# Reworked tail of the mixture phase: final layernorm batches, shared normalisation work, and the stores of the last slot tiles

A Trainium2 kernel in raw Bass, reviewed for correctness before it was run.

## The reference

~~~python
import numpy as np
import jax
import jax.numpy as jnp
def _softmax(x, axis=-1):
    return jax.nn.softmax(x, axis=axis)
def _gelu(x):
    return jax.nn.gelu(x, approximate=True)
def _silu(x):
    return jax.nn.silu(x)
def _sigmoid(x):
    return jax.nn.sigmoid(x)
def _layernorm(x, axis=-1, eps=1e-05):
    m = jnp.mean(x, axis=axis, keepdims=True)
    v = jnp.var(x, axis=axis, keepdims=True)
    return (x - m) / jnp.sqrt(v + eps)
def _scatter_add(tgt, idx, src, axis=0):
    return tgt.at[idx].add(src)
def _segment_sum(src, seg, n):
    return jax.ops.segment_sum(src, seg, n)
kernel_name = 'mk_seq_postln_d1_jaxref_r4_d1227e'
def setup_inputs(seed: int=0):
    np.random.seed(seed)
    _w = jnp.asarray
    def _L0_attn_setup():
        import jax, jax.numpy as jnp
        import numpy as np
        import math
        N_HEAD = 16
        N_EMBD = 512
        HEAD_DIM = 128
        N_LAYER = 24
        EPS = 1e-05
        def _get_alibi_slopes(n_heads):
            def pow2(n):
                start = 2 ** (-2 ** (-(math.log2(n) - 3)))
                return [start * start ** i for i in range(n)]
            if math.log2(n_heads).is_integer():
                return pow2(n_heads)
            c = 2 ** math.floor(math.log2(n_heads))
            s = pow2(c)
            extra = _get_alibi_slopes(2 * c)
            return s + extra[0::2][:n_heads - c]
        ALIBI_SLOPES = jnp.asarray(np.array(_get_alibi_slopes(N_HEAD), dtype=np.float32))
        def rmsnorm(x, w, eps=EPS):
            xf = x.astype(jnp.float32)
            out = xf * jax.lax.rsqrt(jnp.mean(xf * xf, axis=-1, keepdims=True) + eps)
            return (out * w.astype(jnp.float32)).astype(x.dtype)
        key = jax.random.key(seed)
        ks = jax.random.split(key, 8)
        B, T, C, H, D = (2, 512, N_EMBD, N_HEAD, HEAD_DIM)
        sc = 1.0 / math.sqrt(C)
        proj_std = 0.5 / math.sqrt(C) / math.sqrt(N_LAYER)
        return {'x': jax.random.normal(ks[0], (B, T, C), jnp.float32), 'Wq': jax.random.normal(ks[1], (C, H * D), jnp.float32) * sc, 'Wk': jax.random.normal(ks[2], (C, H * D), jnp.float32) * sc, 'Wv': jax.random.normal(ks[3], (C, H * D), jnp.float32) * sc, 'Wproj': jax.random.normal(ks[4], (H * D, C), jnp.float32) * proj_std, 'q_rms_w': jnp.ones((D,), jnp.float32), 'k_rms_w': jnp.ones((D,), jnp.float32), 'subln_w': jnp.ones((D,), jnp.float32)}
    _L0_attn_in = _L0_attn_setup()
    def _L0_ffn_setup():
        import jax, jax.numpy as jnp
        import numpy as np
        NUM_EXPERTS = 8
        TOP_K = 2
        key = jax.random.key(seed)
        k1, k2, k3, k4 = jax.random.split(key, 4)
        B, T, C, E, D = (4, 512, 512, NUM_EXPERTS, 512)
        scale = 0.02
        return {'x': jax.random.normal(k1, (B, T, C), dtype=jnp.float32), 'w_router': jax.random.normal(k2, (C, E), dtype=jnp.float32) * scale, 'w_fc': jax.random.normal(k3, (E, C, D), dtype=jnp.float32) * scale, 'w_proj': jax.random.normal(k4, (E, D, C), dtype=jnp.float32) * scale}
    _L0_ffn_in = _L0_ffn_setup()
    _d = {'L0_attn_x': _L0_attn_in['x'], 'L0_attn_Wq': _L0_attn_in['Wq'], 'L0_attn_Wk': _L0_attn_in['Wk'], 'L0_attn_Wv': _L0_attn_in['Wv'], 'L0_attn_Wproj': _L0_attn_in['Wproj'], 'L0_attn_q_rms_w': _L0_attn_in['q_rms_w'], 'L0_attn_k_rms_w': _L0_attn_in['k_rms_w'], 'L0_attn_subln_w': _L0_attn_in['subln_w'], 'L0_ffn_w_router': _L0_ffn_in['w_router'], 'L0_ffn_w_fc': _L0_ffn_in['w_fc'], 'L0_ffn_w_proj': _L0_ffn_in['w_proj']}
    _x0 = _d['L0_attn_x']
    _d['L0_attn_x'] = jax.random.normal(jax.random.fold_in(jax.random.key(seed), 1), (4, 512, 512), dtype=_x0.dtype)
    del _x0
    return _d
def reference(L0_attn_x, L0_attn_Wq, L0_attn_Wk, L0_attn_Wv, L0_attn_Wproj, L0_attn_q_rms_w, L0_attn_k_rms_w, L0_attn_subln_w, L0_ffn_w_router, L0_ffn_w_fc, L0_ffn_w_proj):
    def _L0_attn_ref(x, Wq, Wk, Wv, Wproj, q_rms_w, k_rms_w, subln_w):
        import jax, jax.numpy as jnp
        import numpy as np
        import math
        N_HEAD = 16
        N_EMBD = 512
        HEAD_DIM = 128
        N_LAYER = 24
        EPS = 1e-05
        def _get_alibi_slopes(n_heads):
            def pow2(n):
                start = 2 ** (-2 ** (-(math.log2(n) - 3)))
                return [start * start ** i for i in range(n)]
            if math.log2(n_heads).is_integer():
                return pow2(n_heads)
            c = 2 ** math.floor(math.log2(n_heads))
            s = pow2(c)
            extra = _get_alibi_slopes(2 * c)
            return s + extra[0::2][:n_heads - c]
        ALIBI_SLOPES = jnp.asarray(np.array(_get_alibi_slopes(N_HEAD), dtype=np.float32))
        def rmsnorm(x, w, eps=EPS):
            xf = x.astype(jnp.float32)
            out = xf * jax.lax.rsqrt(jnp.mean(xf * xf, axis=-1, keepdims=True) + eps)
            return (out * w.astype(jnp.float32)).astype(x.dtype)
        B, T, C = x.shape
        H, D = (N_HEAD, HEAD_DIM)
        q = (x @ Wq).reshape(B, T, H, D)
        k = (x @ Wk).reshape(B, T, H, D)
        v = (x @ Wv).reshape(B, T, H, D)
        q = rmsnorm(q, q_rms_w)
        k = rmsnorm(k, k_rms_w)
        idx = jnp.arange(T)
        dist = jnp.maximum(idx[:, None] - idx[None, :], 0).astype(jnp.float32)
        bias = -dist[None, :, :] * ALIBI_SLOPES[:, None, None]
        causal = idx[:, None] >= idx[None, :]
        scale = 1.0 / math.sqrt(D)
        scores = jnp.einsum('bthd,bshd->bhts', q, k) * scale + bias[None]
        scores = jnp.where(causal[None, None], scores, -jnp.inf)
        attn = jax.nn.softmax(scores, axis=-1)
        y = jnp.einsum('bhts,bshd->bhtd', attn, v)
        y = rmsnorm(y, subln_w)
        y = y.transpose(0, 2, 1, 3).reshape(B, T, H * D)
        return y @ Wproj
    def _L0_ffn_ref(x, w_router, w_fc, w_proj):
        import jax, jax.numpy as jnp
        import numpy as np
        NUM_EXPERTS = 8
        TOP_K = 2
        B, T, C = x.shape
        E = w_fc.shape[0]
        x_flat = x.reshape(-1, C)
        N = x_flat.shape[0]
        router_logits = x_flat @ w_router
        top_vals, top_idx = jax.lax.top_k(router_logits, TOP_K)
        probs = jax.nn.softmax(top_vals, axis=-1)
        rows = jnp.arange(N)[:, None]
        w_tok = jnp.zeros((N, E), dtype=x.dtype).at[rows, top_idx].add(probs)
        h = jnp.einsum('nc,ecd->ned', x_flat, w_fc)
        h = jnp.square(jax.nn.relu(h))
        y = jnp.einsum('ned,edc->nec', h, w_proj)
        out = jnp.einsum('nec,ne->nc', y, w_tok)
        return out.reshape(B, T, C)
    x = L0_attn_x
    x = _layernorm(x + _L0_attn_ref(x, L0_attn_Wq, L0_attn_Wk, L0_attn_Wv, L0_attn_Wproj, L0_attn_q_rms_w, L0_attn_k_rms_w, L0_attn_subln_w), axis=-1)
    x = _layernorm(x + _L0_ffn_ref(x, L0_ffn_w_router, L0_ffn_w_fc, L0_ffn_w_proj), axis=-1)
    return x
_drawn_inputs = setup_inputs
def setup_inputs(seed=0):
    import zlib
    import numpy as np
    out = dict(_drawn_inputs(seed))
    spreads = {'L0_attn_q_rms_w': (1.0, 0.2),
     'L0_attn_k_rms_w': (1.0, 0.2),
     'L0_attn_subln_w': (1.0, 0.2)}
    factors = {}
    for name, (base, spread) in spreads.items():
        noise = np.random.default_rng([zlib.crc32(name.encode()), seed]).standard_normal(out[name].shape)
        drawn = base * np.exp(spread * noise) if base else spread * noise
        out[name] = jnp.asarray(drawn.astype(out[name].dtype))
    for name, factor in factors.items():
        out[name] = (out[name] * factor).astype(out[name].dtype)
    return out
~~~

## The kernel before

This version passed the check below.

Parts that the change does not touch are left out, as marked.

~~~python
from contextlib import ExitStack
import numpy as np
import concourse.bass as bass
from concourse import mybir
dt = mybir.dt
F32, F32R = dt.float32, dt.float32r
ALU = mybir.AluOpType
ACT = mybir.ActivationFunctionType
AX = mybir.AxisListType
P = 128
B, T, C = 4, 512, 512
H, D = 16, 128
EPS = 1e-5
NT = B * T // P
TB = T // P
CT = C // P
HG = 4
NHG = H // HG
GW = HG * D
MASKED = 1e30
GROUP_SLOPE = 2.0 ** (-HG / 2)
E = 8
F = 512
FT = F // P
SLOT_TILES = 2 * NT + E - 1
REGION_TILES = NT + 1
SPARE_TILE = E * REGION_TILES
CLEAR_STEPS = NT - 3
CLEARED = SLOT_TILES // CLEAR_STEPS
EARLY_PADS = 3
WHOLE = 2.0 ** 23
HALF_TILE = (P - 1) / (2.0 * P)
WB = 24
RAW = 8
W_ROUNDS = NHG * CT
YB = 4
# ... lines 37 to 44 left out
def attention_phase(nc, sem, x_t, w_all, qk_w, consts, y_scratch, ident, w_raw, w_hi, w_lo, early_loaded, subln_d, subln, yn):
# ... lines 46 to 48 left out
    with ctx:
        def sb(name, shape, dtype=F32):
            return ctx.enter_context(nc.sbuf_tensor(name, shape, dtype))
# ... lines 52 to 80 left out
        def ps(name):
            return ctx.enter_context(nc.psum_tensor(name, [P, GW], F32))
# ... lines 83 to 111 left out
        FIRST = ((1, 0), (0, CT), (2, 0))
# ... lines 113 to 255 left out
        def _(pool):
            def rstd(ms, r, summed, ready, count):
                pool.wait_ge(summed, count)
                nc.gpsimd.tensor_tensor(r, ms, half[:, :], ALU.pow).then_inc(ready, 1)
            def rstd_y(count):
                rstd(y_ms, y_r, y_summed, y_rstd, count)
# ... lines 262 to 276 left out
        def _(dve):
# ... lines 278 to 282 left out
            def normalise(out, src, r, ready, count, done):
                dve.wait_ge(ready, count)
                nc.vector.tensor_tensor(heads(out), heads(src[:, :]),
                                        r.unsqueeze(2).to_broadcast([P, HG, D]), ALU.mult).then_inc(done, 1)
            def split_x(parity, count):
                dve.wait_ge(x_rounded, count)
                nc.vector.tensor_tensor(x_lo[:, parity, :], x_raw[:, parity, :], x_hi[:, parity, :],
                                        ALU.subtract).then_inc(x_ready, 1)
            def split_q(i, count):
                dve.wait_ge(q_rounded, count)
# ... lines 293 to 310 left out
            def split_first(s, m, at):
                for c in range(CT):
                    dve.wait_ge(w_rounded, s * CT + c + 1)
                    blk = w_block(0, m, c)
                    nc.vector.tensor_tensor(w_lo[:, blk, :], w_raw[:, at + c, :], w_hi[:, blk, :],
                                            ALU.subtract).then_inc(w_ready, 1)
            split_x(0, 1)
            split_first(0, *FIRST[0])
            split_first(1, *FIRST[1])
            dve.wait_ge(const_loaded, 64)
            nc.vector.tensor_tensor(q_scale[:, :], qkw[:, 0:1], qkw[:, 1:2], ALU.mult).then_inc(scale_set, 1)
            dve.wait_ge(scale_set, 1)
            nc.vector.tensor_scalar(q_scale[:, :], q_scale[:, :], -float(D) ** -0.5, None, ALU.mult)\
# ... lines 324 to 347 left out
            def body(hg, b, last):
                it = hg * B + b
                for i in range(TB):
# ... lines 351 to 383 left out
                    if i < 3:
                        dve.wait_ge(w_rounded, it * 3 + 3 * CT + i + 1)
                        blk = w_block((hg + 1) % 2, i, b)
                        nc.vector.tensor_tensor(
                            one(w_lo[:, bass.ds(blk, 1), :]), one(w_raw[:, bass.ds(raw_block(it, i), 1), :]),
                            one(w_hi[:, bass.ds(blk, 1), :]), ALU.subtract).then_inc(w_ready, 1)
            set_biases()
            with dve.Fori(0, NHG - 1) as hg:
# ... lines 392 to 513 left out
def mixture_phase(nc, sem, y_scratch, w_last, subln, early_loaded, wait_for_y, x_d, w_router, route_consts, w_experts,
# ... lines 515 to 518 left out
    with ctx:
        def sb(name, shape, dtype=F32):
            return ctx.enter_context(nc.sbuf_tensor(name, shape, dtype))
# ... lines 522 to 563 left out
        def ps(name):
            return ctx.enter_context(nc.psum_tensor(name, [P, C], F32))
# ... lines 566 to 591 left out
        LAST = NHG - 1
        def tile_of(tiles, t):
            return tiles[t] if isinstance(t, int) else rows_of(tiles[bass.ds(t, 1), :, :])
        def route_sync(sp):
            def load_y(t, b):
                src = y_tiles[t] if isinstance(t, int) else \
                    y_tiles[bass.ds(t, 1), :, :, :].rearrange("o p g c -> (o p) g c")
                sp.dma_start(y_raw[:, b, :, :], src).then_inc(y_loaded[b], 16)
# ... lines 600 to 609 left out
            def step(s, b, h):
# ... lines 611 to 615 left out
                if not before_step(s, 1) and not (isinstance(s, int) and s == NT - 1):
                    sp.wait_ge(summed, s)
                    sp.nop(nofuse=True)
                    load_x(s + 1, 1 - b)
                if s_between(s, 1, CLEAR_STEPS):
                    dst = y_slots[:, (s - 1) * CLEARED:s * CLEARED, :] if isinstance(s, int) else \
                        y_slots[:, bass.ds((s - 1) * CLEARED, CLEARED), :]
                    sp.dma_start(dst, zeros[:, :].unsqueeze(1).to_broadcast([P, CLEARED, C])).then_inc(y_cleared, 16)
            sp.wait_ge(set_up, 5)
            sp.dma_start(slots_g.rearrange("(p k) o -> p (k o)", p=P), zeros[:, 0:SPARE_TILE + 1]).then_inc(g_cleared, 16)
# ... lines 626 to 630 left out
        def route_scalar(act):
# ... lines 632 to 635 left out
            def keep_x1(t, b):
                act.wait_ge(x1_turned, t + 1)
                nc.scalar.activation(x1_t[:, :], x1_ps[:, :], ACT.Copy).then_inc(x1_t_ready, 1)
                out = x1[:, t, :] if isinstance(t, int) else one(x1[:, bass.ds(t, 1), :])
                nc.scalar.activation(out, x1_now[:, b, :], ACT.Copy).then_inc(x1_kept, 1)
            def second_weight(t, b):
                act.wait_ge(gap_ready, t + 1)
                act.wait_ge(gates_ready, t + 1)
                src = gap[:, t:t + 1] if isinstance(t, int) else gap[:, bass.ds(t, 1)]
                nc.scalar.activation(second[:, b:b + 1], src, ACT.Exp).then_inc(second_ready, 1)
            act.wait_ge(early_loaded, 32)
# ... lines 647 to 664 left out
        def route_gpsimd(pool):
# ... lines 666 to 670 left out
            def split_expert(m):
                pool.wait_ge(we_loaded[m], 32)
                for c in range(CT):
                    blk = expert_block(0) + m * CT + c
                    nc.gpsimd.tensor_tensor(w_lo[:, blk, :], w_raw[:, (1 - m) * CT + c, :], w_hi[:, blk, :],
                                            ALU.subtract).then_inc(we_split, 1)
            pool.wait_ge(y_turned, NHG)
            load_expert(0)
            pool.wait_ge(wp_ready, HG)
            load_expert(1)
            def inverse_std(t):
                pool.wait_ge(var_ready, t + 1)
                nc.gpsimd.tensor_tensor(var_eps[:, :], mean_var[:, 1:2], eps[:, :], ALU.add).then_inc(var_biased, 1)
                pool.wait_ge(var_biased, t + 1)
                nc.gpsimd.tensor_tensor(rstd[:, :], var_eps[:, :], half[:, :], ALU.pow).then_inc(rstd_ready, 1)
            def dispatch(t, b):
                pool.wait_ge(slots_ready, t + 1)
# ... lines 688 to 718 left out
        def route_vector(dve):
            def split_y(g, count):
                dve.wait_ge(yt_rounded, count)
                nc.vector.scalar_tensor_tensor(yt_lo[:, g, :], turn_ps[g][:, :], subln[:, 0:1],
                                               yt_hi[:, g, :], ALU.mult, ALU.subtract).then_inc(yt_ready, 1)
            def add_residual(t, b, loaded):
                dve.wait_ge(projected, t + 1)
# ... lines 726 to 732 left out
            def layernorm(t, b, sent):
# ... lines 734 to 739 left out
                nc.vector.tensor_scalar(x1_now[:, b, :], res[:, :], mean_var[:, 0:1], rstd[:, 0:1],
                                        ALU.subtract, ALU.mult).then_inc(x1_ready, 1)
            def choose(t):
                dve.wait_ge(routed, t + 1)
# ... lines 744 to 749 left out
                nc.vector.max_index(best_at[:, :], best[:, :], logits[:, :]).then_inc(best_placed, 1)
                out = gap[:, t:t + 1] if isinstance(t, int) else gap[:, bass.ds(t, 1)]
                nc.vector.tensor_tensor(out, best[:, 1:2], best[:, 0:1], ALU.subtract).then_inc(gap_ready, 1)
                dve.wait_ge(best_placed, t + 1)
                nc.vector.tensor_copy(choice[:, :], best_at[:, 0:2]).then_inc(chosen, 1)
# ... lines 755 to 760 left out
            def gates(t, b):
# ... lines 762 to 765 left out
                dve.wait_ge(first_share, t + 1)
                nc.vector.tensor_tensor(gate_now[:, b, 1:2], second[:, b:b + 1], gate_now[:, b, 0:1], ALU.mult)\
                    .then_inc(gates_ready, 1)
            def place(t, b, sent):
# ... lines 770 to 774 left out
                nc.vector.tensor_tensor(pick[:, :, :], taken[:, :, :],
                                        next_slot[:, :].unsqueeze(1).to_broadcast([P, 2, E]), ALU.mult)\
                    .then_inc(picked, 1)
                dve.wait_ge(picked, t + 1)
# ... lines 779 to 781 left out
                nc.vector.tensor_copy(slot_now[:, b, :], slot_f[:, :]).then_inc(slots_ready, 1)
                out = slot[:, t, :] if isinstance(t, int) else one(slot[:, bass.ds(t, 1), :])
                nc.vector.tensor_copy(out, slot_f[:, :])
                dve.wait_ge(run_ready, t + 2)
                out = run_at[:, t, :] if isinstance(t, int) else one(run_at[:, bass.ds(t, 1), :])
                nc.vector.tensor_copy(out, run[:, E - 2:E]).then_inc(run_noted, 1)
            def slot_tables():
# ... lines 789 to 798 left out
                then(nc.vector.tensor_tensor_scan(end_tile[:, :], ones[:, 0:E], n_tiles[:, :], 0.0,
                                                  ALU.mult, ALU.add))
                tile_numbers = tiles[:, :].rearrange("p (k e) -> p k e", e=E)
                then(nc.vector.tensor_tensor(past[:, :, :], tile_numbers,
                                             end_tile[:, :].unsqueeze(1).to_broadcast([P, SLOT_TILES, E]), ALU.is_ge))
                then(nc.vector.tensor_tensor(past_n[:, :, :], past[:, :, :],
                                             n_tiles[:, :].unsqueeze(1).to_broadcast([P, SLOT_TILES, E]), ALU.mult))
                nc.vector.tensor_reduce(owner_f[:, :], past[:, :, :], AX.X, ALU.add)
                then(nc.vector.tensor_reduce(start_f[:, :], past_n[:, :, :], AX.X, ALU.add))
                then(nc.vector.tensor_tensor(start_f[:, :], tile_numbers[:, :, 0], start_f[:, :], ALU.subtract))
                then(nc.vector.scalar_tensor_tensor(place_f[:, :], owner_f[:, :], float(REGION_TILES), start_f[:, :],
                                                    ALU.mult, ALU.add))
                nc.vector.tensor_scalar(from_tile[:, :], place_f[:, :], float(SPARE_TILE), None, ALU.min)
                nc.vector.tensor_scalar(owner[:, :], owner_f[:, :], float(E - 1), None, ALU.min)
# ... lines 813 to 823 left out
            for h in range(HG):
                dve.wait_ge(wp_rounded, h + 1)
                blk = proj_block(LAST * HG + h)
                nc.vector.tensor_tensor(w_lo[:, blk, :], w_raw[:, h, :], w_hi[:, blk, :],
                                        ALU.subtract).then_inc(wp_ready, 1)
            def step(s, b, h):
                turning = not (isinstance(s, int) and s == NT - 1)
# ... lines 831 to 842 left out
                if not before_step(s, 1):
                    layernorm(s - 1, 1 - b, None if before_step(s, 3) else 32 * h - 32 + 32 * b)
                if turning:
                    split_y(1, s * NHG + NHG + 2)
# ... lines 847 to 915 left out
            turn_x1(NT - 1, 1)
            route(NT - 1)
            rank(NT - 1)
        WT = CT + FT
        gs = sb("gs", [P, YB])
        beyond = sb("beyond", [P, 2 * NT, E - 1])
        shrink = sb("shrink", [P, E - 1])
        shift = sb("shift", [P, 2 * NT])
        place_y = sb("place_y", [P, 2 * NT])
        slot_y = sb("slot_y", [P, 2, NT], dt.uint32)
        negative = sb("negative", [P, P], F32R)
        due_f = sb("due_f", [P, NT, 2])
        due = sb("due", [P, 2, NT], dt.int32)
        xs, hid, yo = y_raw[:, 0, 0:2, :], y_raw[:, 0, 2:4, :], y_raw[:, 1, :, :]
        xt_hi, ht_hi = yt_hi[:, 0:2, :], yt_hi[:, 2:4, :]
        xt_lo, ht_lo = yt_lo[:, 0:2, :], yt_lo[:, 2:4, :]
        relu = x_nat[:, 0, :]
        end_stats = sb("stats3", [P, NT, 6])
        end_mean_var = sb("mean_var3", [P, NT, 2])
        end_var = sb("var_eps3", [P, NT])
        RB, GB = 4, 8
        END_BATCHES = ((0, GB), (GB, GB + RB), (GB + RB, NT))
        ACT_TILES = tuple(range(GB, NT, 2))
        end_half = sb("half3", [P, GB])
        minus_mean = sb("minus_mean", [P, NT])
        end_rstd = sb("rstd3", [P, NT])
        xt_ps, h_ps = turn_ps[0:2], turn_ps[2:4]
        ht_ps, ye_ps = [out_ps[0], x1_ps], [out_ps[1], router_ps]
        end_set_up = sem("e_set_up")
        table_done = sem("slot_step")
        slots_known = sem("slots_known")
        g_loaded = [sem(f"g_loaded{y}") for y in range(YB)]
        we_cast = sem("we_loaded")
        xs_loaded = [sem("xs_loaded0"), sem("xs_loaded1")]
        xs_turned, xt_rounded, xt_ready = sem("xs_turned"), sem("xt_rounded"), sem("xt_ready")
        up_done, relu_done, hid_ready = sem("up_done"), sem("relu_done"), sem("hid_ready")
        hid_turned, ht_rounded, ht_ready = sem("hid_turned"), sem("ht_rounded"), sem("ht_ready")
        down_done, yo_ready = sem("down_done"), sem("yo_ready")
        negative_set, x_rest, hid_rest = sem("negative_set"), sem("x_rest"), sem("hid_rest")
        yo_stored = [sem(f"yo_stored{y}") for y in range(YB)]
        second_gathered = [sem(f"second_gathered{t}") for t in range(GB)]
        first_gathered, end_stats_done = [sem("first_gathered0"), sem("first_gathered1")], sem("e_stats_done")
        end_var_ready, end_var_biased, end_rstd_ready = sem("e_var_ready"), sem("e_var_biased"), sem("e_rstd_ready")
        rows_summed = sem("rows_summed")
        mean_ready, fin_ready, fin_scaled = sem("mean_ready"), sem("fin_ready"), sem("fin_scaled")
        fin_stored = sem("fin_stored")
        g_slots = slots_g.rearrange("(k p) c -> k p c", p=P)
        y_slot = slots_y.rearrange("(k p) c -> k p c", p=P)
        out_tiles = out_d.rearrange("(t p) c -> t p c", p=P)
        LOOPED = (SLOT_TILES - 4) // YB
        ALONE = SLOT_TILES - 3
        def slot_steps(engine, slot_step):
            with engine.Fori(0, LOOPED) as quad:
                for y in range(YB):
                    slot_step(quad * YB + y, y % 2, quad * 2 + y // 2, y, quad)
            for k in range(YB * LOOPED, SLOT_TILES):
                slot_step(k, k % 2, k // 2, k % YB, k // YB)
        def alone(k):
            return isinstance(k, int) and k >= ALONE
        def more(k, ahead):
            return (k if isinstance(k, int) else YB * LOOPED - 1) + ahead < SLOT_TILES
        def slots_sync(sp):
            for y in range(YB):
                sp.nop(nofuse=True).then_inc(yo_stored[y], 16)
            def tile_at(k):
                return sp.value_load(from_tile[0:1, k:k + 1] if isinstance(k, int) else from_tile[0:1, bass.ds(k, 1)],
                                     min_val=0, max_val=SPARE_TILE)
            def load_rows(at, b):
                sp.dma_start(xs[:, b, :], rows_of(x_slots[bass.ds(at, 1), :, :])).then_inc(xs_loaded[b], 16)
            def load_gates(at, y):
                sp.dma_start(gs[:, y:y + 1], rows_of(g_slots[bass.ds(at, 1), :, :])).then_inc(g_loaded[y], 16)
            for b in range(2):
                sp.wait_ge(dispatched[b], 32 * (NT // 2))
            sp.wait_ge(tables_known, 1)
            for k in range(4):
                if k < EARLY_PADS:
                    sp.wait_ge(padded[k], 16)
                else:
                    sp.wait_ge(padded[EARLY_PADS], 16 * (E - EARLY_PADS + 1))
                at = tile_at(k)
                if k >= 2:
                    sp.wait_ge(xs_turned, k - 1)
                load_rows(at, k % 2)
                if k == 1:
                    for e in range(EARLY_PADS, E):
                        pad(sp, e)
            for b in range(2):
                sp.wait_ge(gates_sent[b], 32 * (NT // 2))
            for k in range(YB):
                load_gates(tile_at(k), k)
            def slot_step(k, b, h, y, q):
                if more(k, 4):
                    at = tile_at(k + 4)
                if more(k, 4):
                    sp.wait_ge(xs_turned, k + 3)
                    sp.nop(nofuse=True)
                    load_rows(at, b)
                sp.wait_ge(yo_ready, k + 1)
                sp.nop(nofuse=True)
                out = y_slot[k] if isinstance(k, int) else rows_of(y_slot[bass.ds(k, 1), :, :])
                sp.dma_start(out, yo[:, y, :]).then_inc(yo_stored[y], 16)
                if more(k, 4):
                    load_gates(at, y)
            sp.wait_ge(y_cleared, 16 * CLEAR_STEPS)
            slot_steps(sp, slot_step)
            for t in range(NT):
                if t in ACT_TILES:
                    sp.wait_ge(fin_scaled, (t - GB) // 2 + 1)
                else:
                    sp.wait_ge(fin_ready, t + 1 if t < GB else GB + (t - GB + 1) // 2)
                sp.dma_start(out_tiles[t], x1[:, t, :]).then_inc(fin_stored, 16)
            sp.wait_ge(fin_stored, 16 * NT)
        def slots_gpsimd(pool):
            def load_and_split(e, end):
                blk = expert_block(e)
                src = w_experts[e] if isinstance(e, int) else rows_of(w_experts[bass.ds(e, 1), :, :])
                if not (isinstance(e, int) and e == 1):
                    pool.dma_start(w_raw[:, :, :].rearrange("p s f -> p (s f)"), src).then_inc(raw_loaded, 16)
                if end is not None:
                    pool.wait_ge(down_done, end)
                    pool.nop(nofuse=True)
                hi = w_hi[:, blk:blk + WT, :] if isinstance(e, int) else w_hi[:, bass.ds(blk, WT), :]
                pool.dma_start(hi.rearrange("p s f -> p (s f)"), src).then_inc(we_cast, 16)
                pool.wait_ge(raw_loaded, 16 * e)
                pool.wait_ge(we_cast, 16 * e)
                for s in range(WT):
                    hi, lo = (w[:, blk + s, :] if isinstance(e, int) else one(w[:, bass.ds(blk + s, 1), :])
                              for w in (w_hi, w_lo))
                    nc.gpsimd.tensor_tensor(lo, w_raw[:, s, :], hi, ALU.subtract).then_inc(we_split, 1)
                pool.wait_ge(we_split, WT * e + WT)
            for b in range(2):
# ... lines 1047 to 1053 left out
            def rows_stored(j, t):
                end = pool.value_load(due[0:1, j, t:t + 1], min_val=1, max_val=SLOT_TILES)
                for y in range(YB):
                    pool.wait_ge(yo_stored[y], (end + (YB - 1 - y)) // YB * 16 + 16)
                pool.nop(nofuse=True)
            def gather(t, j, done):
                pool.indirect_dma_start(x1[:, t, :], None, slots_y,
                                        bass.IndirectOffsetOnAxis(ap=slot_y[:, j, t:t + 1], axis=0),
                                        compute_op=ALU.add).then_inc(done, 16)
            def end_inverse_std(first, last):
                pool.wait_ge(end_var_biased, last)
                nc.gpsimd.tensor_tensor(end_rstd[:, first:last], end_var[:, first:last], end_half[:, 0:last - first],
                                        ALU.pow).then_inc(end_rstd_ready, last - first)
            pool.wait_ge(slots_known, 2)
            pool.wait_ge(x1_kept, NT)
            pool.wait_ge(end_set_up, 1)
            for t in range(NT):
                rows_stored(0, t)
                gather(t, 0, first_gathered[t // GB])
            for t in range(NT):
                rows_stored(1, t)
                if t % GB == 0:
                    pool.wait_ge(first_gathered[t // GB], 16 * GB)
                if t >= GB:
                    pool.wait_ge(second_gathered[t - GB], 16)
                if t < GB:
                    gather(t, 1, second_gathered[t])
                else:
                    pool.indirect_dma_start(w_raw[:, t - GB, :], None, slots_y,
                                            bass.IndirectOffsetOnAxis(ap=slot_y[:, 1, t:t + 1], axis=0))\
                        .then_inc(second_gathered[t - GB], 16)
                if t == NT - 3:
                    end_inverse_std(*END_BATCHES[0])
            end_inverse_std(*END_BATCHES[1])
            end_inverse_std(*END_BATCHES[2])
        def slots_scalar(act):
            act.nop(nofuse=True).then_inc(hid_ready, 1)
            nc.scalar.activation(negative[:, :], ident[:, :], ACT.Copy, scale=-1.0).then_inc(negative_set, 1)
            def round_x(b, count):
                act.wait_ge(xs_turned, count)
                nc.scalar.activation(xt_hi[:, b, :], xt_ps[b][:, :], ACT.Copy).then_inc(xt_rounded, 1)
            def rectify(b, k):
                act.wait_ge(up_done, k + 1)
                act.wait_ge(hid_ready, k + 1)
                nc.scalar.activation(relu[:, :], h_ps[b][:, :], ACT.Relu).then_inc(relu_done, 1)
            round_x(0, 1)
            rectify(0, 0)
            round_x(1, 2)
            def slot_step(k, b, h, y, q):
                act.wait_ge(hid_turned, k + 1)
                nc.scalar.activation(ht_hi[:, b, :], ht_ps[b][:, :], ACT.Copy).then_inc(ht_rounded, 1)
                if alone(k):
                    act.wait_ge(hid_rest, k - ALONE + 1)
                    nc.scalar.activation(ht_lo[:, b, :], ht_ps[b][:, :], ACT.Copy).then_inc(ht_ready, 1)
                if more(k, 1):
                    rectify(1 - b, k + 1)
                    if alone(k):
                        act.wait_ge(relu_done, k + 2)
                        nc.scalar.activation(hid[:, 1 - b, :], relu[:, :], ACT.Square).then_inc(hid_ready, 1)
                if more(k, 2):
                    round_x(b, k + 3)
                    if alone(k):
                        act.wait_ge(x_rest, k - ALONE + 1)
                        nc.scalar.activation(xt_lo[:, b, :], xt_ps[b][:, :], ACT.Copy).then_inc(xt_ready, 1)
                act.wait_ge(down_done, k + 1)
                act.wait_ge(yo_stored[y], q * 16 + 16)
                act.wait_ge(g_loaded[y], q * 16 + 16)
                nc.scalar.activation(yo[:, y, :], ye_ps[b][:, :], ACT.Copy, scale=gs[:, y:y + 1]).then_inc(yo_ready, 1)
            slot_steps(act, slot_step)
            for t in ACT_TILES:
                act.wait_ge(mean_ready, t - GB + 1)
                nc.scalar.activation(x1[:, t, :], x1[:, t, :], ACT.Identity, scale=end_rstd[:, t:t + 1],
                                     bias=minus_mean[:, t:t + 1]).then_inc(fin_scaled, 1)
        def slots_vector(dve):
            steps = [0]
            def then(op):
                steps[0] += 1
                op.then_inc(table_done, 1)
                dve.wait_ge(table_done, steps[0])
            nc.vector.memset(end_half[:, :], -0.5).then_inc(end_set_up, 1)
            all_slots = slot[:, :, :].rearrange("p t j -> p (t j)")
            then(nc.vector.tensor_tensor(beyond[:, :, :], all_slots.unsqueeze(2).to_broadcast([P, 2 * NT, E - 1]),
                                         bases[:, 1:E].unsqueeze(1)
                                         .to_broadcast([P, 2 * NT, E - 1]), ALU.is_gt))
            then(nc.vector.tensor_scalar(shrink[:, :], n_tiles[:, 0:E - 1], -float(REGION_TILES), float(P),
                                         ALU.add, ALU.mult))
            then(nc.vector.tensor_tensor(beyond[:, :, :], beyond[:, :, :],
                                         shrink[:, :].unsqueeze(1).to_broadcast([P, 2 * NT, E - 1]), ALU.mult))
            then(nc.vector.tensor_reduce(shift[:, :], beyond[:, :, :], AX.X, ALU.add))
            then(nc.vector.tensor_tensor(place_y[:, :], all_slots, shift[:, :], ALU.add))
# ... lines 1144 to 1147 left out
            dve.wait_ge(run_noted, NT)
            then(nc.vector.tensor_scalar(due_f[:, :, :], run_at[:, :, :], 1.0 / P, HALF_TILE, ALU.mult, ALU.add))
            then(nc.vector.tensor_scalar(due_f[:, :, :], due_f[:, :, :], WHOLE, None, ALU.add))
            for j in range(2):
                then(nc.vector.tensor_scalar(due[:, j, :], due_f[:, :, j], WHOLE + (E - 2 + j) * REGION_TILES,
                                             end_tile[:, E - 3 + j:E - 2 + j], ALU.subtract, ALU.add))
            dve.nop(nofuse=True).then_inc(slots_known, 1)
            def split_x(b, count):
                dve.wait_ge(xt_rounded, count)
                nc.vector.tensor_tensor(xt_lo[:, b, :], xt_ps[b][:, :], xt_hi[:, b, :], ALU.subtract)\
                    .then_inc(xt_ready, 1)
            def square(b, count):
                dve.wait_ge(relu_done, count)
                nc.vector.tensor_tensor(hid[:, b, :], relu[:, :], relu[:, :], ALU.mult).then_inc(hid_ready, 1)
            split_x(0, 1)
            square(0, 1)
            split_x(1, 2)
            def slot_step(k, b, h, y, q):
                if alone(k):
                    return
                dve.wait_ge(ht_rounded, k + 1)
                nc.vector.tensor_tensor(ht_lo[:, b, :], ht_ps[b][:, :], ht_hi[:, b, :], ALU.subtract)\
                    .then_inc(ht_ready, 1)
                if more(k, 1):
                    square(1 - b, k + 2)
                if more(k, 2):
                    split_x(b, k + 3)
            slot_steps(dve, slot_step)
            def aggregate(t):
                dve.wait_ge(end_stats_done, t + 1)
                nc.vector.bn_aggr(end_mean_var[:, t, :], end_stats[:, t, :]).then_inc(end_var_ready, 1)
            def bias_variance(first, last):
                dve.wait_ge(end_var_ready, last)
                nc.vector.tensor_scalar(end_var[:, first:last], end_mean_var[:, first:last, 1], EPS, None, ALU.add)\
                    .then_inc(end_var_biased, last - first)
            def scale_mean(first, last):
                dve.wait_ge(end_rstd_ready, last)
                nc.vector.scalar_tensor_tensor(minus_mean[:, first:last], end_mean_var[:, first:last, 0], -1.0,
                                               end_rstd[:, first:last], ALU.mult, ALU.mult)\
                    .then_inc(mean_ready, last - first)
            def normalise_rows(tiles):
                for t in tiles:
                    nc.vector.tensor_scalar(x1[:, t, :], x1[:, t, :], end_mean_var[:, t, 0:1], end_rstd[:, t:t + 1],
                                            ALU.subtract, ALU.mult).then_inc(fin_ready, 1)
            for t in range(NT):
                if t == NT - 2:
                    dve.wait_ge(end_rstd_ready, GB)
                    normalise_rows(range(0, 4))
                if t == NT - 1:
                    normalise_rows(range(4, 6))
                dve.wait_ge(second_gathered[t % GB], 16 * (t // GB + 1))
                if t >= GB:
                    if t == GB:
                        dve.wait_ge(first_gathered[1], 16 * GB)
                    nc.vector.tensor_tensor(x1[:, t, :], x1[:, t, :], w_raw[:, t - GB, :], ALU.add)\
                        .then_inc(rows_summed, 1)
                    dve.wait_ge(rows_summed, t - GB + 1)
                nc.vector.bn_stats(end_stats[:, t, :], x1[:, t, :]).then_inc(end_stats_done, 1)
                if t >= 1:
                    aggregate(t - 1)
                for first, last in END_BATCHES:
                    if t == last:
                        bias_variance(first, last)
            aggregate(NT - 1)
            bias_variance(*END_BATCHES[2])
            normalise_rows(range(6, GB))
            scale_mean(*END_BATCHES[1])
            normalise_rows((GB + 1, GB + 3))
            scale_mean(*END_BATCHES[2])
            normalise_rows((GB + 5, GB + 7))
        def slots_tensor(pe):
            def turn_x(b, loaded):
                pe.wait_ge(xs_loaded[b], loaded)
                for c in range(CT):
                    mm = nc.tensor.transpose(xt_ps[b][:, c * P:(c + 1) * P], xs[:, b, c * P:(c + 1) * P], ident[:, :])
                mm.then_inc(xs_turned, 1)
            def turn_remainder(out, src, hi, b, rounded, count, done):
                pe.wait_ge(rounded, count)
                for c in range(CT):
                    nc.tensor.matmul(out[:, c * P:(c + 1) * P], src[:, b, c * P:(c + 1) * P], ident[:, :],
                                     start=(c == 0), stop=False)
                nc.tensor.matmul(out[:, :], negative[:, :], hi[:, b, :], start=False, stop=True).then_inc(done, 1)
            def times(out, b, hi, lo, first_block, between=None):
                for c in range(CT):
                    if c == CT // 2 and between is not None:
                        between()
                    for part in range(3):
                        a = (hi, hi, lo)[part][:, b, c * P:(c + 1) * P]
                        w = one((w_hi, w_lo, w_hi)[part][:, bass.ds(first_block + c, 1), :])
                        mm = nc.tensor.matmul(out[:, :], a, w, start=(c == part == 0), stop=(c == CT - 1 and part == 2))
                return mm
            def load_owner(k):
                at = owner[0:1, k:k + 1] if isinstance(k, int) else owner[0:1, bass.ds(k, 1)]
                return pe.value_load(at, min_val=0, max_val=E - 1)
            def up(b, e, count, between=None):
# ... lines 1243 to 1249 left out
            def slot_step(k, b, h, y, q):
# ... lines 1251 to 1254 left out
                hid_remainder, x_remainder = None, None
                if alone(k):
                    if k == ALONE:
                        pe.wait_ge(negative_set, 1)
                    def hid_remainder():
# ... lines 1260 to 1262 left out
                if more(k, 1):
                    up(1 - b, load_owner(k + 1), k + 2, hid_remainder)
                elif alone(k):
                    hid_remainder()
                if more(k, 2):
                    turn_x(b, h * 16 + 32)
                e = load_owner(k)
                pe.wait_ge(ht_ready, k + 1)
                times(ye_ps[b], b, ht_hi, ht_lo, expert_block(e) + CT, x_remainder if more(k, 2) else None)\
                    .then_inc(down_done, 1)
            slot_steps(pe, slot_step)
# ... lines 1274 to 1279 left out
        def _(act):
            route_scalar(act)
            slots_scalar(act)
        @block.gpsimd
        def _(pool):
            route_gpsimd(pool)
# ... lines 1286 to 1294 left out
def build(nc, a, out_d):
    y_scratch = nc.dram_tensor("y_scratch", [NHG * NT + 1, P, GW], F32).ap()
    slots_x = nc.dram_tensor("slots_x", [(SPARE_TILE + 1) * P, C], F32).ap()
    slots_g = nc.dram_tensor("slots_g", [(SPARE_TILE + 1) * P, 1], F32).ap()
    slots_y = nc.dram_tensor("slots_y", [SLOT_TILES * P, C], F32).ap()
    ctx = ExitStack()
    with ctx:
        def sem(name):
            return ctx.enter_context(nc.semaphore(name))
        def sb(name, shape, dtype=F32):
            return ctx.enter_context(nc.sbuf_tensor(name, shape, dtype))
# ... lines 1306 to 1316 left out
        zeros = sb("zeros", [P, C])
        y_cleared = sem("y_cleared")
        padded = [sem(f"padded{i}") for i in range(EARLY_PADS + 1)]
        def pad(engine, e):
# ... lines 1321 to 1328 left out
        shared = (ident, w_raw, w_hi, w_lo,
                  sb("x1", [P, NT, C]),
                  sb("slot", [P, NT, 2]),
                  sem("we_split"), sem("raw_loaded"), [sem("dispatched0"), sem("dispatched1")],
                  [sem("gates_sent0"), sem("gates_sent1")])
        mixture_phase(nc, sem, y_scratch, a["w_last"], subln, early_loaded, wait_for_y, a["x"], a["w_router"],
                      (a["before"], a["experts"], a["bases"], a["floors"], a["tiles"]), a["w_experts"],
                      x1_now, slot_now, run_i, zeros, slots_x, slots_g, slots_y, y_cleared, out_d, tables, shared)
def layout(inputs):
    x = np.ascontiguousarray(inputs["L0_attn_x"]).reshape(B * T, C)
# ... lines 1339 to 1366 left out
def kernel(**inputs):
# ... lines 1368 to 1371 left out
    aps = {n: nc.dram_tensor(f"in_{n}", v.shape, F32, kind="ExternalInput").ap() for n, v in arrays.items()}
    out_d = nc.dram_tensor("out", [B * T, C], F32, kind="ExternalOutput").ap()
# ... lines 1374 to 1377 left out
~~~

## The change

The end of the kernel is shortened by spreading work over engines that would otherwise wait. The inverse standard deviations of the final layernorm are computed in four batches of four tiles instead of one of eight and two of four, so the first rows are normalised and sent out earlier. Tiles 6 and 7 are normalised on GpSimd while VectorE finishes the statistics. The last three slot tiles are stored from ScalarE's own DMA queue right after ScalarE writes them, instead of by way of the sync engine.

~~~diff
--- before.py
+++ after.py
@@ -933,11 +933,12 @@
         end_stats = sb("stats3", [P, NT, 6])
         end_mean_var = sb("mean_var3", [P, NT, 2])
         end_var = sb("var_eps3", [P, NT])
         RB, GB = 4, 8
-        END_BATCHES = ((0, GB), (GB, GB + RB), (GB + RB, NT))
+        END_BATCHES = ((0, 4), (4, 8), (8, 12), (12, 16))
         ACT_TILES = tuple(range(GB, NT, 2))
-        end_half = sb("half3", [P, GB])
+        POOL_TILES = (6, 7)
+        end_half = sb("half3", [P, RB])
         minus_mean = sb("minus_mean", [P, NT])
         end_rstd = sb("rstd3", [P, NT])
         xt_ps, h_ps = turn_ps[0:2], turn_ps[2:4]
         ht_ps, ye_ps = [out_ps[0], x1_ps], [out_ps[1], router_ps]
@@ -957,8 +958,9 @@
         first_gathered, end_stats_done = [sem("first_gathered0"), sem("first_gathered1")], sem("e_stats_done")
         end_var_ready, end_var_biased, end_rstd_ready = sem("e_var_ready"), sem("e_var_biased"), sem("e_rstd_ready")
         rows_summed = sem("rows_summed")
         mean_ready, fin_ready, fin_scaled = sem("mean_ready"), sem("fin_ready"), sem("fin_scaled")
+        fin_pooled = sem("fin_pooled")
         fin_stored = sem("fin_stored")
         g_slots = slots_g.rearrange("(k p) c -> k p c", p=P)
         y_slot = slots_y.rearrange("(k p) c -> k p c", p=P)
         out_tiles = out_d.rearrange("(t p) c -> t p c", p=P)
@@ -1003,8 +1005,10 @@
                 sp.wait_ge(gates_sent[b], 32 * (NT // 2))
             for k in range(YB):
                 load_gates(tile_at(k), k)
             def slot_step(k, b, h, y, q):
+                if alone(k):
+                    return
                 if more(k, 4):
                     at = tile_at(k + 4)
                 if more(k, 4):
                     sp.wait_ge(xs_turned, k + 3)
@@ -1020,10 +1024,12 @@
             slot_steps(sp, slot_step)
             for t in range(NT):
                 if t in ACT_TILES:
                     sp.wait_ge(fin_scaled, (t - GB) // 2 + 1)
+                elif t in POOL_TILES:
+                    sp.wait_ge(fin_pooled, t - POOL_TILES[0] + 1)
                 else:
-                    sp.wait_ge(fin_ready, t + 1 if t < GB else GB + (t - GB + 1) // 2)
+                    sp.wait_ge(fin_ready, t + 1 if t < GB else GB - 2 + (t - GB + 1) // 2)
                 sp.dma_start(out_tiles[t], x1[:, t, :]).then_inc(fin_stored, 16)
             sp.wait_ge(fin_stored, 16 * NT)
         def slots_gpsimd(pool):
             def load_and_split(e, end):
@@ -1081,12 +1087,18 @@
                 else:
                     pool.indirect_dma_start(w_raw[:, t - GB, :], None, slots_y,
                                             bass.IndirectOffsetOnAxis(ap=slot_y[:, 1, t:t + 1], axis=0))\
                         .then_inc(second_gathered[t - GB], 16)
+                if t == GB + 1:
+                    end_inverse_std(*END_BATCHES[0])
                 if t == NT - 3:
-                    end_inverse_std(*END_BATCHES[0])
-            end_inverse_std(*END_BATCHES[1])
+                    end_inverse_std(*END_BATCHES[1])
             end_inverse_std(*END_BATCHES[2])
+            pool.wait_ge(end_rstd_ready, GB)
+            for t in POOL_TILES:
+                nc.gpsimd.tensor_scalar(x1[:, t, :], x1[:, t, :], end_mean_var[:, t, 0:1], end_rstd[:, t:t + 1],
+                                        ALU.subtract, ALU.mult).then_inc(fin_pooled, 1)
+            end_inverse_std(*END_BATCHES[3])
         def slots_scalar(act):
             act.nop(nofuse=True).then_inc(hid_ready, 1)
             nc.scalar.activation(negative[:, :], ident[:, :], ACT.Copy, scale=-1.0).then_inc(negative_set, 1)
             def round_x(b, count):
@@ -1118,8 +1130,13 @@
                 act.wait_ge(down_done, k + 1)
                 act.wait_ge(yo_stored[y], q * 16 + 16)
                 act.wait_ge(g_loaded[y], q * 16 + 16)
                 nc.scalar.activation(yo[:, y, :], ye_ps[b][:, :], ACT.Copy, scale=gs[:, y:y + 1]).then_inc(yo_ready, 1)
+                if alone(k):
+                    if k == ALONE:
+                        act.wait_ge(y_cleared, 16 * CLEAR_STEPS)
+                    act.wait_ge(yo_ready, k + 1)
+                    act.dma_start(y_slot[k], yo[:, y, :]).then_inc(yo_stored[y], 16)
             slot_steps(act, slot_step)
             for t in ACT_TILES:
                 act.wait_ge(mean_ready, t - GB + 1)
                 nc.scalar.activation(x1[:, t, :], x1[:, t, :], ACT.Identity, scale=end_rstd[:, t:t + 1],
@@ -1189,13 +1206,11 @@
                 for t in tiles:
                     nc.vector.tensor_scalar(x1[:, t, :], x1[:, t, :], end_mean_var[:, t, 0:1], end_rstd[:, t:t + 1],
                                             ALU.subtract, ALU.mult).then_inc(fin_ready, 1)
             for t in range(NT):
-                if t == NT - 2:
-                    dve.wait_ge(end_rstd_ready, GB)
-                    normalise_rows(range(0, 4))
-                if t == NT - 1:
-                    normalise_rows(range(4, 6))
+                if t == NT - 5:
+                    dve.wait_ge(end_rstd_ready, RB)
+                    normalise_rows(range(0, RB))
                 dve.wait_ge(second_gathered[t % GB], 16 * (t // GB + 1))
                 if t >= GB:
                     if t == GB:
                         dve.wait_ge(first_gathered[1], 16 * GB)
@@ -1208,13 +1223,14 @@
                 for first, last in END_BATCHES:
                     if t == last:
                         bias_variance(first, last)
             aggregate(NT - 1)
-            bias_variance(*END_BATCHES[2])
-            normalise_rows(range(6, GB))
-            scale_mean(*END_BATCHES[1])
+            bias_variance(*END_BATCHES[3])
+            dve.wait_ge(end_rstd_ready, GB)
+            normalise_rows(range(RB, RB + 2))
+            scale_mean(*END_BATCHES[2])
             normalise_rows((GB + 1, GB + 3))
-            scale_mean(*END_BATCHES[2])
+            scale_mean(*END_BATCHES[3])
             normalise_rows((GB + 5, GB + 7))
         def slots_tensor(pe):
             def turn_x(b, loaded):
                 pe.wait_ge(xs_loaded[b], loaded)
~~~

## The check

The check is the build for the chip, then a run in the instruction-level simulator with its race detector on. The run must end, and the outputs must be finite and agree with the reference within bounds. The ways it can end:

A. it passes
B. a data race: two accesses to the same memory (SBUF, PSUM or DRAM) that nothing orders, a PSUM bank conflict among them
C. a semaphore race: a wait that different increments can meet, or an increment or clear that is not ordered with a wait and can change what the wait sees
D. deadlock or hang: instructions wait on each other for ever, whether the build finds the cycle, the simulator stops, or the run times out
E. NaN or inf turns up in an output or on the way
F. wrong values: finite, but they differ from the reference by more than the check allows
G. a read of memory that was never written or still holds another tile's data, or an access out of bounds
H. the build refuses the kernel: no space, an operand or instruction that the hardware rules do not allow, or a check of the builder such as low-precision accumulation
I. the chip stops the program with an error

## The review, before the run

Constants used below: NT = 16, SLOT_TILES = 39, YB = 4, LOOPED = 8, ALONE = 36, CLEAR_STEPS = 13. Steps 0 to 31 are looped, 32 to 38 are Python integers, and `alone` holds for 36, 37 and 38.

**Slot stores moved to ScalarE (least trusted: a second DMA queue now feeds `yo_stored` and `slots_y`).**
- Sync returns early for k = 36 to 38. `more(k, 4)` is already false from k = 35, so only the store is skipped, with no row or gate load lost.
- ScalarE writes `yo[:, y, :]`, then waits `act.wait_ge(yo_ready, k + 1)`. ScalarE is the only incrementer, once per step, so the DMA cannot read `yo` early.
- The write after `y_cleared` is guarded by `act.wait_ge(y_cleared, 16 * CLEAR_STEPS)` at k = 36, the same total of 208 that sync waits for.
- `yo_stored[y]` starts at 16. At k = 36, q = 9, so ScalarE waits for 160, meaning sync's stores 0, 4, …, 32 have landed. Only then can the ScalarE DMA raise it to 176. Steps 37 and 38 are alike for y = 1 and 2, so increments from the two queues never mix below one threshold.
- `rows_stored` with end = 39 waits for 176, 176, 176 and 160. The reachable totals are 10, 10, 10 and 9 stores plus the initial 16, which match.
- No later step reuses these `yo` buffers. Tail stores beyond the largest `due` were not waited for by value before either.

**Batches and `end_rstd_ready`.**
- `bias_variance` runs at t = 4, 8 and 12 and after the loop. At each point `aggregate(t - 1)` has just been issued, so `end_var_ready` reaches `last`. `end_var_biased` steps 4, 8, 12, 16, exactly what `end_inverse_std` waits for.
- GpSimd runs batch 0 after gather 9, batch 1 after gather 13, and batches 2 and 3 after the loop. Of the second gathers, VectorE needs only 0 to 4 to bias batch 0, 0 to 8 for batch 1, and 0 to 12 for batch 2. All are issued before the matching GpSimd wait.
- VectorE waits for `end_rstd_ready` ≥ 4 at t = 11, and batch 0 does not depend on that step. Its wait for 8 comes after it has biased batch 3. No cycle was found.
- `end_half` is now `[P, RB]`, and every batch reads four columns.

**Tiles 6 and 7 on GpSimd.**
- `pool.wait_ge(end_rstd_ready, GB)` covers batch 1. Increments come from one in-order engine, so 8 cannot be reached without it. This also closes the GpSimd-to-GpSimd read of `end_rstd`.
- `end_mean_var` 6 and 7 are ordered through `end_var_biased` ≥ 8, which follows `end_var_ready` ≥ 8.
- VectorE's `bn_stats` reads of `x1` finish before `bn_aggr`, by `end_stats_done`.
- The accumulating gathers into tiles 6 and 7 were waited for by GpSimd at t = 14 and 15 through `second_gathered[t - GB]`. The first gathers were waited for at t = 0.
- VectorE no longer normalises these tiles: its list is 0–3, 4–5, 9, 11, 13, 15.
- `tensor_scalar` on GpSimd has SBUF operands only and fp32 `[P, 1]` scalars. The visible GpSimd arithmetic is all `tensor_tensor`, so a refused operand form is the remaining build risk, with one more semaphore besides.

**Output counts.**
- `fin_ready`: tiles 0–5 give 1–6; tiles 9, 11, 13, 15 give 7–10. Sync waits for `GB - 2 + (t - GB + 1) // 2` = 7, 8, 9, 10.
- `fin_pooled`: waits of 1 and 2 for tiles 6 and 7.
- `fin_scaled`: 1 to 4 for tiles 8, 10, 12 and 14. `mean_ready` rises by 4 twice, and the waits are 1, 3, 5, 7, so tiles 12 and 14 need the second batch.
- All sixteen tiles are normalised once, and `fin_stored` still totals 256.

**VectorE early normalisation.** Tiles 0–3 at t = 11 follow `end_rstd_ready` ≥ 4, which follows their statistics and second gathers. Tiles 9 and 11 follow `scale_mean(8, 12)`, which waits for 12; tiles 13 and 15 follow the wait for 16.

**Numerics.** The formulas are unchanged. GpSimd does the same subtract and multiply in fp32.

Chances: A 87, B 3, C 2, D 2, E 0.5, F 1, G 0.5, H 3.5, I 0.5.

Forecast: A

## The result

The version failed with a semaphore race.

~~~text
SemaphoreRace: The program ends on core 0 but no engine of the core is ordered after these semaphore increments. Wait for each on core 0 before the program ends (a plain Pool drain also waits for Pool's own DMAs):
  semaphore $232 yo_stored0: Activation (I-3628) (incremented it to 176)
  semaphore $233 yo_stored1: Activation (I-3643) (incremented it to 176)
  semaphore $234 yo_stored2: Activation (I-3653) (incremented it to 176)
~~~

## The repair

A later version passed the same check. Against the failing version:

~~~diff
--- before.py
+++ after.py
@@ -1135,18 +1135,20 @@
                     if k == ALONE:
                         act.wait_ge(y_cleared, 16 * CLEAR_STEPS)
                     act.wait_ge(yo_ready, k + 1)
                     act.dma_start(y_slot[k], yo[:, y, :]).then_inc(yo_stored[y], 16)
             slot_steps(act, slot_step)
             for t in ACT_TILES:
                 act.wait_ge(mean_ready, t - GB + 1)
                 nc.scalar.activation(x1[:, t, :], x1[:, t, :], ACT.Identity, scale=end_rstd[:, t:t + 1],
                                      bias=minus_mean[:, t:t + 1]).then_inc(fin_scaled, 1)
+            for k in range(ALONE, SLOT_TILES):
+                act.wait_ge(yo_stored[k % YB], 16 * (k // YB + 2))
         def slots_vector(dve):
             steps = [0]
             def then(op):
                 steps[0] += 1
                 op.then_inc(table_done, 1)
                 dve.wait_ge(table_done, steps[0])
             nc.vector.memset(end_half[:, :], -0.5).then_inc(end_set_up, 1)
             all_slots = slot[:, :, :].rearrange("p t j -> p (t j)")
             then(nc.vector.tensor_tensor(beyond[:, :, :], all_slots.unsqueeze(2).to_broadcast([P, 2 * NT, E - 1]),
~~~

## Why

The fault is that the change hands three DMA stores to a second issuer, and nothing is certain to wait for their completion.

**The lines.** With SLOT_TILES = 39, `ALONE = SLOT_TILES - 3` is 36, so `alone(k)` holds for k = 36, 37 and 38. In those steps the sync engine now returns at once. ScalarE issues `act.dma_start(y_slot[k], yo[:, y, :]).then_inc(yo_stored[y], 16)` with y = 0, 1 and 2.

**The arithmetic.**
- Each `yo_stored[y]` starts at 16, from sync's `sp.nop(nofuse=True).then_inc(yo_stored[y], 16)`.
- For y = 0, the stores of k = 0, 4, …, 32 are nine and bring it to 160. The store of k = 36 brings it to 176. The same count holds for y = 1 and y = 2.
- These are the three semaphores, the engine and the value 176 in the message.

**Who waits for 176.** There are two kinds of wait on `yo_stored` in the printed code.
- ScalarE's `act.wait_ge(yo_stored[y], q * 16 + 16)` asks for 160 at q = 9. It stands before the DMA in the same step, and ScalarE has no later step on that y.
- GpSimd's `rows_stored` waits for `(end + (YB - 1 - y)) // YB * 16 + 16`, where `end` is read at run time from `due` with `min_val=1, max_val=SLOT_TILES`. It reaches 176 for y = 0 only when `end` is at least 37, for y = 1 at least 38, and for y = 2 at least 39.

No constant wait for 176 is printed, so in the printed code completion is waited for only if the routing puts rows far enough up. The message says that in this run no engine was ordered after any of the three increments.

At the end, sync waits for `fin_stored`, which counts other DMAs. ScalarE finishes with the activations over `ACT_TILES`. The program can therefore end while these three increments are still outstanding.

**The repair.** After its last activation, ScalarE runs `act.wait_ge(yo_stored[k % YB], 16 * (k // YB + 2))` for k = 36 to 38. This gives 16 * (9 + 2) = 176 on y = 0, 1 and 2. It matches the final counts and does not depend on the data. ScalarE cannot finish until each store has completed, so this cures the fault and does not only silence the check. Because it stands after the `ACT_TILES` loop, it does not hold back the last rows.

The rest of the change has nothing to do with the message: the four layernorm batches, `POOL_TILES`, `fin_pooled` and the new `fin_ready` thresholds. The repair leaves them all as they were, and the repaired version passes.

**What is not settled.** The version before also had no constant wait for 176, and it passed. There sync issued these stores, and later sync issued the output stores whose `fin_stored` it waits for. A checker that counts a waited-for later DMA of the same queue as ordering the earlier ones would explain that pass, but no run isolates it. The values of `due` in the failing run are not printed either. They may have stayed too low, or the checker may not count waits of that kind.

## On a chip

Wrong output is unlikely, since, if `due` is right, `rows_stored` waits for a slot tile's store before a gather that needs it, and only unneeded tiles go unwaited; this rests on the code, part of which is left out. The Trainium skill's page "DMA: Bandwidth & Descriptors" says that only the full completion increment shows the data has landed, so on a chip the kernel could in principle end with a store or its increment outstanding. No chip run is shown, and the remaining output work probably outlasts these stores.

## The review in hindsight

The review put its least trust in the right place, the second DMA queue feeding `yo_stored`, and counted the totals to 176 correctly. It went wrong at "Tail stores beyond the largest `due` were not waited for by value before either." That sentence states the gap, then treats it as safe because the earlier version had it too.

It assumed, without checking, that whatever made the earlier version acceptable would carry over. The change may alter exactly that: the stores moved from sync, which later issues and waits for output DMAs, to ScalarE, which after these three issues no DMA in the printed tail and waits for none.

The line "`rows_stored` with end = 39 waits for 176, 176, 176 and 160" tested only the largest value. `min_val=1` in the same function shows that this wait is not guaranteed.

One search would have shown the gap before any run, though not by itself the verdict, since the version before has the same gap and passed. After `act.dma_start(y_slot[k], yo[:, y, :])`, no wait with a fixed threshold of 176 on `yo_stored` follows on any engine in the printed code, and the `fin_stored` total that the review checked counts other DMAs. Letter C got 2 in 100.

## What to carry to other kernels

When a DMA moves to another issuing engine, find the wait that proves its last increment, and check that it holds for every input. For that last increment, a wait with a run-time threshold holds for every input only at its smallest value. Check the end of the program as well: each DMA semaphore's final total needs some engine that is ordered after it before the program ends, for instance by a wait for it (a plain Pool drain also waits for Pool's own DMAs). A gap that passed on one queue is no evidence for another.
